# A change to a kernel

A Trainium2 kernel in Tile for eight cores. Each change is traced through the code before it is run; then its result is given, and at the end why.

## The inputs

From the reference program:

~~~python
kernel_name = 'mk_prb_d1_jaxref_r4_88d2cc'
~~~

The reference program's inputs, by name, type and shape, before any split over the cores:

~~~text
L0_attn_x: bfloat16 [16, 512, 256]
L0_attn_Wq: bfloat16 [256, 256]
L0_attn_Wk: bfloat16 [256, 256]
L0_attn_Wv: bfloat16 [256, 256]
L0_attn_Wo: bfloat16 [256, 256]
L0_attn_qn_w: bfloat16 [16]
L0_attn_kn_w: bfloat16 [16]
L0_ffn_centroids: bfloat16 [8, 256]
L0_ffn_ln_g: bfloat16 [256]
L0_ffn_ln_b: bfloat16 [256]
L0_ffn_w1: bfloat16 [8, 256, 1024]
L0_ffn_b1: bfloat16 [8, 1024]
L0_ffn_w2: bfloat16 [8, 1024, 256]
L0_ffn_b2: bfloat16 [8, 256]
~~~

## The kernel

This version passes the check below. Parts that the changes do not touch are left out, as marked.

~~~python
import numpy as np
from statistics import NormalDist
import concourse.bass as bass
import concourse.tile as tile
from concourse import mybir
F32 = mybir.dt.float32
BF16 = mybir.dt.bfloat16
I32 = mybir.dt.int32
ALU = mybir.AluOpType
ACT = mybir.ActivationFunctionType
AX = mybir.AxisListType
GROUPS = [list(range(8))]
SH8 = ("core_a", "core_b", "hbm")
ZS = 33.0
ROUNDS = 3
NS = 24
HALFWIN = 16.0
def input_shard_spec():
    return {
        "L0_ffn_w1": (SH8, None, None),
        "L0_ffn_b1": (SH8, None),
        "L0_ffn_w2": (SH8, None, None),
        "L0_ffn_b2": (SH8, None),
    }
class Plan:
    def __init__(self, nc, t0):
        self.names = {id(nc.vector): "V", id(nc.scalar): "S", id(nc.gpsimd): "G", id(nc.tensor): "T", id(nc.sync): "D"}
        self.t = dict.fromkeys("VSGTD", t0)
        self.acc = {}
        self.pools = {}
        self.order = {}
        self.live = {}
        self.done = set()
        self.lock = None
        self.table = None
    def can_alloc(self, tag):
        o, n = self.order.setdefault(tag, []), self.pools[tag][1]
        return len(o) < n or o[-n] not in self.live
    def alloc(self, tag, shape, dt, name):
        tile = self.pools[tag][0](shape, dt, name)
        o, n = self.order[tag], self.pools[tag][1]
        if len(o) >= n:
            self.acc[tile.tensor.name] = self.acc.get(o[-n], [])
        o.append(tile.tensor.name)
        self.live[tile.tensor.name] = tag
        return tile
    def free(self, tile):
        self.live.pop(tile.tensor.name)
    @staticmethod
    def span(ap):
        off = ap.offset
        if not isinstance(off, int):
            return 0, 1 << 30
        dims = [tuple(d) for d in ap.ap]
        inner = dims[1:]
        if dims[0][0] > 0:
            off %= dims[0][0]
        return off, off + sum(abs(s) * (n - 1) for s, n in inner if isinstance(s, int)) + 1
    def accesses(self, op):
        f, a, k = op
        res = []
        seq = [("out" if i == 0 else "in", v) for i, v in enumerate(a)] + list(k.items())
        for key, v in seq:
            if v is None:
                continue
            if hasattr(v, "ap") and hasattr(v, "axis"):
                v = v.ap
            if hasattr(v, "tensor") and hasattr(v, "ap"):
                lo, hi = self.span(v)
                res.append((v.tensor.name, lo, hi, key in ("out", "accum_out"), v))
        return res
    @staticmethod
    def size(ap):
        n = 1
        for _, c in list(ap.ap)[1:]:
            n *= c
        return n
    def cost(self, eng, op, acc):
        f, a, k = op
        name = f.__name__
        outs = [x[4] for x in acc if x[3]]
        n = max(self.size(x[4]) for x in acc)
        if eng == "D":
            return 0.06, 2.0
        if name == "indirect_dma_start":
            return 0.96, 2.2
        if eng == "T":
            n = self.size(outs[0])
            f32 = any(x[4].dtype == F32 for x in acc if not x[3])
            rows = list(acc[1][4].ap)[0][1]
            return 0.03 + n * 0.00083 * (4 if f32 and name == "matmul" else 1.5 if f32 else 1) * (0.5 if rows == 32 else 1), 0
        if eng == "S":
            c = 0.14 + 0.000746 * n
            fn = str(k["func"])
            tab = "g" if "elu" in fn else "e" if "Copy" not in fn else self.table
            if tab != self.table and self.table:
                c += 1.28
            return c, 0
        fast = all(x[4].dtype == BF16 and "PSUM" not in str(x[4].space) for x in acc if self.size(x[4]) > 8)
        if eng == "G":
            return 0.1 + n * 0.0011, 0
        if fast:
            return 0.07 + n * (0.0003 if name in ("tensor_scalar", "tensor_copy") else 0.00052), 0
        return 0.07 + n * 0.00104, 0
    def ready(self, eng, acc):
        t = 0.0
        for name, lo, hi, wr, _ in acc:
            for l, h, end, e, w in self.acc.get(name, ()):
                if (w or wr) and l < hi and lo < h:
                    t = max(t, end + (0.0 if e == eng == "T" else 0.13 if e == eng else 0.22))
        return t
    def issue(self, eng, op, acc, rdy):
        f, a, k = op
        c, lat = self.cost(eng, op, acc)
        s = max(self.t[eng], rdy)
        self.t[eng] = s + c
        if eng == "S":
            fn = str(k["func"])
            if "Copy" not in fn:
                self.table = "g" if "elu" in fn else "e"
        for name, lo, hi, wr, _ in acc:
            l = self.acc.get(name, [])
            if wr:
                l = [x for x in l if not (lo <= x[0] and x[1] <= hi)]
            if len(l) > 40:
                l = l[-40:]
            self.acc[name] = l + [(lo, hi, s + c + lat, eng, wr)]
        f(*a, **k)
        return s
    def handle(self, v):
        if v[0] == "mark":
            return True, None
        if v[0] == "wait":
            return v[1] in self.done, None
        if v[0] == "alloc":
            return (True, self.alloc(*v[1])) if self.can_alloc(v[1][0]) else (False, None)
# ... lines 137 to 142 left out
    def now(self, gen, marks=None):
        reply = None
        while True:
            try:
                v = gen.send(reply)
            except StopIteration:
                return
            reply = None
            if v[0] == "op":
                v[1][0](*v[1][1], **v[1][2])
            elif v[0] == "call":
                v[1]()
            else:
                ok, reply = self.handle(v)
                assert ok, v
                if v[0] == "mark" and marks is not None:
                    marks -= 1
                    if marks == 0:
                        return
    def run(self, seqs):
        heads = {}
        reply = {}
        seqs = {n: (g, b) for n, g, b in seqs}
        while seqs:
            best = None
            moved = True
            while moved:
                moved = False
                for n in list(seqs):
                    while n in seqs and (n not in heads or heads[n][0] not in ("op", "call")):
                        if n in heads:
                            ok, r = self.handle(heads[n])
                            if not ok:
                                break
                            reply[n] = r
                        moved = True
                        try:
                            v = seqs[n][0].send(reply.pop(n, None))
                        except StopIteration:
                            del seqs[n]
                            heads.pop(n, None)
                            break
                        if v[0] == "op":
                            acc = self.accesses(v[1])
                            eng = self.names[id(v[1][0].__self__)]
                            v = ("op", v[1], eng, acc)
                        heads[n] = v
            for n in seqs:
                v = heads[n]
                if v[0] == "op":
                    _, op, eng, acc = v
                    if eng == "S" and self.lock not in (None, n):
                        continue
                    rdy = self.ready(eng, acc)
                elif v[0] == "call":
                    eng, op, acc = v[2], v, [(x, 0, 1 << 30, False, None) for x in v[3]]
                    rdy = self.ready(eng, acc)
                else:
                    continue
                key = max(self.t[eng], rdy) - seqs[n][1]
                if best is None or key < best[0]:
                    best = (key, n, eng, op, acc, rdy)
            if best is None:
                if not seqs:
                    return
                raise RuntimeError("no sequence can go on: " + str({n: heads[n][:2] for n in seqs}))
            _, n, eng, op, acc, rdy = best
            if op[0] == "call":
                s = max(self.t[eng], rdy)
                self.t[eng] = s + op[5]
                for x in op[4]:
                    self.acc.setdefault(x, []).append((0, 1 << 30, s + op[6], eng, True))
                op[1]()
            else:
                self.issue(eng, op, acc, rdy)
            del heads[n]
def op(f, *a, **k):
    return "op", (f, a, k)
def call(f, eng, reads, writes, dur, lat):
    return "call", f, eng, reads, writes, dur, lat
MARK = ("mark",)
def wait(e):
    return "wait", e
def alloc(*a):
    return "alloc", a
def free(t):
    return "free", t
def kernel(tc, ins, outs):
    nc = tc.nc
    with nc.allow_non_contiguous_dma("small parameter loads"):
        _body(tc, nc, ins, outs)
def _body(tc, nc, ins, outs):
# ... lines 235 to 237 left out
    V, S, G, T = nc.vector, nc.scalar, nc.gpsimd, nc.tensor
# ... lines 239 to 251 left out
    def row(v):
        return np.broadcast_to(np.asarray(v, float).reshape(-1), (128, np.size(v)))
# ... lines 254 to 267 left out
    sc_all = nc.dram_tensor("sc_all", [8, 8, 1024], F32)
    h_all = nc.dram_tensor("h_all", [2, 8, 128, 1024], BF16)
    slot_d = nc.dram_tensor("slot_d", [8448, 1], I32)
    ktok_d = nc.dram_tensor("ktok_d", [8192, 8], F32)
    from contextlib import ExitStack
    with ExitStack() as es:
        P = es.enter_context(tc.sbuf_pool(name="P", bufs=1))
        W = es.enter_context(tc.sbuf_pool(name="W", bufs=2))
# ... lines 276 to 279 left out
        def ptile(shape, dt, name):
            return P.tile(shape, dt, name=name)
        def gps(shape, dt, name):
            return ps_g.tile(shape, dt, name=name, tag="g")
        def cps(shape, dt, name):
            return ps_c.tile(shape, dt, name=name, tag="c")
# ... lines 286 to 299 left out
        def C(n):
            return cst[:, offs[n][0]:offs[n][1]]
# ... lines 302 to 311 left out
        G.tensor_scalar(out=idb[:], in0=iod[:], scalar1=0.0, scalar2=None, op0=ALU.is_equal)
# ... lines 313 to 317 left out
        io256b = ptile([128, 256], BF16, "io256b")
        G.tensor_copy(out=io256b[:], in_=io256[:])
# ... lines 320 to 322 left out
        xnT = ptile([128, 8, 2, 128], BF16, "xnT")
# ... lines 324 to 328 left out
        key = ptile([128, 8, 8], F32, "key")
        kT = ptile([8, 1024], F32, "kT")
        RE = {mybir.EngineType.PE, mybir.EngineType.DVE, mybir.EngineType.Activation}
        def stats(h):
            js = slice(h * 4, h * 4 + 4)
            for j in range(h * 4, h * 4 + 4):
                yield op(V.bn_stats, out=st[:, j, :], in_=xo[:, j, :])
            for j in range(h * 4, h * 4 + 4):
                yield op(V.bn_aggr, out=mv[:, j, :], in_=st[:, j, :])
        def r12(h):
            js = slice(h * 4, h * 4 + 4)
            yield op(S.activation, out=rr[:, 2, js], in_=mv[:, js, 1], func=ACT.Ln, scale=1.0 + 1e-5, bias=eps10[:])
            yield op(S.activation, out=rr[:, 1, js], in_=rr[:, 2, js], func=ACT.Exp, scale=-0.5)
        def xnorm(b):
            for j in range(b * 4, b * 4 + 4):
                yield op(V.tensor_scalar, out=xn[:, j, :], in0=xo[:, j, :], scalar1=mean[:, j:j + 1], scalar2=rr[:, 0, j:j + 1], op0=ALU.subtract, op1=ALU.mult)
        def r1(h):
            js = slice(h * 4, h * 4 + 4)
            yield op(S.activation, out=rr[:, 3, js], in_=mv[:, js, 1], func=ACT.Ln, bias=eps5[:])
            yield op(S.activation, out=rr[:, 0, js], in_=rr[:, 3, js], func=ACT.Exp, scale=-0.5)
        def aps_(shape, dt, name):
            return ps_s.tile(shape, dt, name=name, tag="sp")
        WT = {}
        def wtr(n):
            WT[n] = ptile([128, 2, 256], BF16, "T" + n)
            wps = yield alloc("g", [128, 2, 256], BF16, "wps")
            for a in range(2):
                for k in range(2):
                    yield op(T.transpose, wps[:, k, a * 128:(a + 1) * 128], wraw[n][:, a, k * 128:(k + 1) * 128], idb[:])
            yield op(V.tensor_copy, out=WT[n][:], in_=wps[:])
            yield free(wps)
        qkf = ptile([128, 2], F32, "qkf")
        qw = ptile([128, 1], F32, "qw")
        mq = ptile([128, 2], F32, "mq")
        hsel = ptile([128, 32], BF16, "hsel")
        hexp = ptile([128, 128], BF16, "hexp")
        qh = ptile([128, 2, 1024], BF16, "qh")
        kh = ptile([128, 2, 2, 1024], BF16, "kh")
        R = {}
        def prologue(b):
            bs = slice(b * 512, b * 512 + 512)
            def evac(out, in_):
                if b == 0:
                    return op(S.activation, out=out, in_=in_, func=ACT.Copy)
                else:
                    return op(V.tensor_copy, out=out, in_=in_)
            xps = yield alloc("s", [128, 4, 2, 128], BF16, "xps2")
            for j in range(4):
                for k in range(2):
                    yield op(T.transpose, xps[:, j, k, :], xn[:, b * 4 + j, k * 128:(k + 1) * 128], idb[:])
            yield evac(xnT[:, b * 4:b * 4 + 4], xps[:])
            yield free(xps)
            plan.done.add(("xnT", b))
            yield MARK
            if b == 1:
                yield wait(("qk", 0))
            qk = W.tile([128, 4, 512], BF16, name="qk", bufs=1)
            sq = W.tile([128, 4, 512], BF16, name="sq", tag="sqrs", bufs=1)
            for ni, n in enumerate(["Wk", "Wq"]):
                qps = yield alloc("s", [128, 2, 512], F32, "qps")
                for dt in range(2):
                    for k in range(2):
                        yield op(T.matmul, qps[:, dt, :], lhsT=WT[n][:, k, dt * 128:(dt + 1) * 128], rhs=xnT[:, b * 4:b * 4 + 4, k, :], start=(k == 0), stop=(k == 1))
                yield evac(qk[:, ni * 2:ni * 2 + 2, :], qps[:])
                yield free(qps)
                yield op(V.tensor_tensor, out=sq[:, ni * 2:ni * 2 + 2, :], in0=qk[:, ni * 2:ni * 2 + 2, :], in1=qk[:, ni * 2:ni * 2 + 2, :], op=ALU.mult)
                yield MARK
            msp = yield alloc("g", [128, 512], F32, "msp")
            for i in range(4):
                yield op(T.matmul, msp[32 * i:32 * i + 32, :], lhsT=hsel[:], rhs=sq[:, i, :], start=True, stop=True)
            rl = W.tile([128, 512], F32, name="rl", bufs=1)
            yield op(S.activation, out=rl[:], in_=msp[:], func=ACT.Ln, bias=epsr[:])
            yield free(msp)
            rsq = W.tile([128, 512], BF16, name="rsq", bufs=1)
            yield op(S.activation, out=rsq[:], in_=rl[:], func=ACT.Exp, scale=-0.5)
            yield MARK
            rs = W.tile([128, 4, 512], BF16, name="rs", tag="sqrs", bufs=1)
            for ni in range(2):
                rp = yield alloc("s", [128, 2, 512], F32, "rp")
                for dt in range(2):
                    i = ni * 2 + dt
                    yield op(T.matmul, rp[:, dt, :], lhsT=hexp[32 * i:32 * i + 32, :], rhs=rsq[32 * i:32 * i + 32, :], start=True, stop=True)
                yield evac(rs[:, ni * 2:ni * 2 + 2, :], rp[:])
                yield free(rp)
                if ni == 0:
                    kn = qk[:, 0:2, :]
                    yield op(V.tensor_tensor, out=kn, in0=kn, in1=rs[:, 0:2, :], op=ALU.mult)
                    yield op(V.tensor_scalar, out=kh[:, :, 0, bs], in0=kn, scalar1=mq[:, 0:1], scalar2=None, op0=ALU.mult)
                else:
                    yield op(V.tensor_tensor, out=qh[:, :, bs], in0=qk[:, 2:4, :], in1=rs[:, 2:4, :], op=ALU.mult)
                yield MARK
            yield op(V.tensor_scalar, out=kh[:, :, 1, bs], in0=kn, scalar1=mq[:, 1:2], scalar2=None, op0=ALU.mult)
            plan.done.add(("qk", b))
        def values(b):
            yield wait(("xnT", b))
            for j in range(b * 4, b * 4 + 4, 2):
                vps = yield alloc("g", [128, 2, 256], F32, "vps")
                for i in range(2):
                    for k in range(2):
                        yield op(T.matmul, vps[:, i, :], lhsT=xnT[:, j + i, k, :], rhs=WT["Wv"][:, k, :], start=(k == 0), stop=(k == 1))
                yield op(V.tensor_copy, out=va[:, j:j + 2, :, 0:16], in_=vps[:].rearrange("p j (h d) -> p j h d", d=16))
                yield free(vps)
            plan.done.add(("v", b))
        ons = {}
        probs = {}
        def exponentials(units):
            for b, dt, pr in units:
                yield wait(("qk", b))
                for gg in range(2):
                    probs[b, dt, pr, gg] = []
                    for kt in range(4):
                        sp = yield alloc("s", [128, 2, 512], F32, "sp")
                        for g2 in range(2):
                            g = gg * 2 + g2
                            yield op(T.matmul, sp[:, g2, :], lhsT=kh[32 * g:32 * g + 32, dt, pr, b * 512 + kt * 128:b * 512 + (kt + 1) * 128], rhs=qh[32 * g:32 * g + 32, dt, b * 512:b * 512 + 512], start=True, stop=True)
                        pt = yield alloc("pt", [128, 2, 512], BF16, "pt")
                        yield op(S.activation, out=pt[:], in_=sp[:], func=ACT.Exp)
                        yield free(sp)
                        probs[b, dt, pr, gg].append(pt)
                    plan.done.add(("pt", b, dt, pr, gg))
        def averages(units):
            for b, dt, pr in units:
                yield wait(("v", b))
                if b not in ons:
                    ons[b] = W.tile([128, 4, 256], BF16, name="on")
                for gg in range(2):
                    yield wait(("pt", b, dt, pr, gg))
                    if gg == 0:
                        oacc = yield alloc("o", [128, 4, 4, 17], F32, "oacc")
                    pts = probs[b, dt, pr, gg]
                    for g in (2 * gg, 2 * gg + 1):
                        hd = dt * 8 + 2 * g + pr
                        for qt in range(4):
                            for kt in range(4):
                                yield op(T.matmul, oacc[:, qt, g, :], lhsT=pts[kt][:, g % 2, qt * 128:(qt + 1) * 128], rhs=va[:, b * 4 + kt, hd, :], start=(kt == 0), stop=(kt == 3))
                    for pt in pts:
                        yield free(pt)
                rc = W.tile([128, 4, 4], F32, name="rc")
                yield op(V.reciprocal, out=rc[:], in_=oacc[:, :, :, 16])
                yield op(V.tensor_tensor, out=ons[b][:].rearrange("p q (d g r e) -> p q d g r e", d=2, g=4, r=2)[:, :, dt, :, pr, :], in0=oacc[:, :, :, 0:16], in1=rc[:].unsqueeze(3).to_broadcast([128, 4, 4, 16]), op=ALU.mult)
                yield free(oacc)
                if (dt, pr) == (1, 1):
                    plan.done.add(("on", b))
        def epilogue(b):
            yield wait(("on", b))
            yield wait("xx")
            for qt in range(4):
                j = b * 4 + qt
                tps = yield alloc("g", [128, 2, 128], BF16, "tps")
                for k in range(2):
                    yield op(T.transpose, tps[:, k, :], ons[b][:, qt, k * 128:(k + 1) * 128], idb[:])
                oT = W.tile([128, 2, 128], BF16, name="oT")
                yield op(V.tensor_copy, out=oT[:], in_=tps[:])
                yield free(tps)
                aps = yield alloc("g", [128, 256], F32, "aps")
                for k in range(2):
                    yield op(T.matmul, aps[:], lhsT=oT[:, k, :], rhs=WT["Wo"][:, k, :], start=(k == 0), stop=(k == 1))
                yield op(V.tensor_tensor, out=xx[:, j, :], in0=aps[:], in1=xx[:, j, :], op=ALU.add)
                yield free(aps)
                yield MARK
            plan.done.add(("ep", b))
        trib = ptile([128, 128], BF16, "trib")
        G.tensor_copy(out=trib[:], in_=C("tri"))
# ... lines 492 to 499 left out
        nc.sync.dma_start(out=b1[:], in_=ins["L0_ffn_b1"][0, :].rearrange("(k p) -> p k", p=128))
        b2 = ptile([128, 256], BF16, "b2")
        nc.sync.dma_start(out=b2[:], in_=ins["L0_ffn_b2"][0, :].partition_broadcast(128))
        w1 = ptile([128, 2, 1024], BF16, "w1")
        nc.sync.dma_start(out=w1[:], in_=ins["L0_ffn_w1"][0, :, :].rearrange("(k p) f -> p k f", p=128))
        w2 = ptile([128, 8, 256], BF16, "w2")
        nc.sync.dma_start(out=w2[:], in_=ins["L0_ffn_w2"][0, :, :].rearrange("(k p) f -> p k f", p=128))
        tie_t = ptile([128, 2, 256], F32, "tie_t")
        nc.sync.dma_start(out=tie_t[:].rearrange("p a b -> p (a b)"), in_=tie_d[:, :])
        G.tensor_copy(out=hsel[:], in_=C("hsel"))
        G.tensor_copy(out=hexp[:], in_=C("hexp"))
        xx = ptile([128, 8, 256], F32, "xx")
        K = ptile([128, 8, 64], F32, "K")
        plan = Plan(nc, 25.5)
        plan.pools = {"g": (gps, 2), "c": (cps, 1), "s": (aps_, 2), "o": (lambda s, d, n: ps_o.tile(s, d, name=n), 1), "pt": (lambda s, d, n: W.tile(s, d, name=n, bufs=10), 10)}
        D = ptile([128, 16, 64], F32, "D")
# ... lines 516 to 523 left out
        G.tensor_copy(out=th0[:], in_=C("th0"))
# ... lines 525 to 530 left out
        G.tensor_copy(out=pl[:, :, 0], in_=C("cols")[:, 2:3].to_broadcast([128, 8]))
# ... lines 532 to 535 left out
        G.tensor_copy(out=lngf[:], in_=lng[:])
        G.tensor_copy(out=lnbf[:], in_=lnb[:])
        G.tensor_copy(out=b1f[:], in_=b1[:])
# ... lines 539 to 543 left out
        hinT = ptile([128, 2, 8, 128], BF16, "hinT")
        hT = ptile([128, 8, 1024], BF16, "hT")
        hrow = ptile([128, 8, 256], BF16, "hrow")
        ids = {}
        vp = V.partition_id()
        def gather(i0, i1):
            for i in range(i0, i1):
                yield op(G.indirect_dma_start, out=xg[:, i, :], out_offset=None, in_=x2, in_offset=bass.IndirectOffsetOnAxis(ap=ids[i], axis=0))
# ... lines 552 to 554 left out
        def select():
            th = th0
            for rnd in range(ROUNDS):
                cnt = cnts[rnd]
                prev = D[:, 0, :]
                for e in range(7):
                    al = W.tile([128, 64], F32, name="al", bufs=3)
                    yield op(V.scalar_tensor_tensor, out=al[:], in0=K[:, e, :], scalar=th[:, e:e + 1], in1=prev, op0=ALU.is_lt, op1=ALU.mult, accum_out=cnt[:, e + 1:e + 2])
                    prev = al[:]
                sc2 = W.tile([128, 2, 7], F32, name="sc2")
# ... lines 565 to 571 left out
                if rnd < ROUNDS - 1:
                    th = W.tile([128, 7], F32, name="th")
# ... lines 574 to 584 left out
            rows = ptile([128, 8], F32, "rows")
# ... lines 586 to 588 left out
            yield op(T.matmul, offp[:, 0:8], lhsT=C("tri"), rhs=rows[:], start=True, stop=True)
            yield op(T.matmul, offp[:, 8:16], lhsT=C("ones"), rhs=rows[:], start=True, stop=True)
            offs_t = ptile([128, 16], F32, "offs_t")
            yield op(V.tensor_copy, out=offs_t[:], in_=offp[:, 0:16])
            R["offs_t"] = offs_t
            plan.done.add("offs")
            oo = ptile([128, 2], F32, "oo")
            yield op(V.tensor_scalar, out=oo[:, 0:1], in0=offs_t[:, bass.ds(vp, 1)], scalar1=-2048.0, scalar2=None, op0=ALU.add)
            yield op(V.tensor_tensor, out=own[:], in0=own[:], in1=C("c64"), op=ALU.mult)
            mo = ptile([128, NS], F32, "mo")
            for k in range(NS // 8):
                yield op(V.max, out=mo[:, 8 * k:8 * k + 8], in_=own[:])
                if k < NS // 8 - 1:
                    own2 = W.tile([128, 64], F32, name="own2")
                    yield op(V.match_replace, out=own2[:], in_to_replace=mo[:, 8 * k:8 * k + 8], in_values=own[:], imm_value=0.0)
                    own = own2
            vo = ptile([128, NS], F32, "vo")
            yield op(V.tensor_scalar, out=vo[:], in0=mo[:], scalar1=0.5, scalar2=None, op0=ALU.is_ge)
            osc = ptile([128, NS], F32, "osc")
            yield op(V.scalar_tensor_tensor, out=osc[:], in0=C("ions"), scalar=oo[:, 0:1], in1=vo[:], op0=ALU.add, op1=ALU.mult)
            posi = ptile([128, NS], I32, "posi")
            yield op(V.tensor_scalar, out=posi[:], in0=osc[:], scalar1=2048.0, scalar2=None, op0=ALU.add)
            yield op(V.tensor_scalar, out=posi[:], in0=posi[:], scalar1=127, scalar2=None, op0=ALU.bitwise_and)
            lof = ptile([128, NS], F32, "lof")
            yield op(V.tensor_scalar, out=lof[:], in0=posi[:], scalar1=1.0, scalar2=None, op0=ALU.add)
            hif = ptile([128, NS], F32, "hif")
            yield op(V.scalar_tensor_tensor, out=hif[:], in0=osc[:], scalar=2049.0, in1=lof[:], op0=ALU.add, op1=ALU.subtract)
            co = ptile([128, NS], F32, "co")
            yield op(V.tensor_scalar, out=co[:], in0=mo[:], scalar1=-1.0, scalar2=64.0, op0=ALU.mult, op1=ALU.add)
            oh8 = ptile([128, NS, 8], BF16, "oh8")
            yield op(V.tensor_tensor, out=oh8[:], in0=hif[:].unsqueeze(2).to_broadcast([128, NS, 8]), in1=C("iota8h").unsqueeze(1).to_broadcast([128, NS, 8]), op=ALU.is_equal)
            rhs = ptile([128, NS, 16], BF16, "rhs")
            yield op(V.tensor_scalar, out=rhs[:, :, 0:8], in0=oh8[:], scalar1=C("cols")[:, 2:3], scalar2=None, op0=ALU.mult)
            yield op(V.tensor_tensor, out=rhs[:, :, 8:16], in0=oh8[:], in1=co[:].unsqueeze(2).to_broadcast([128, NS, 8]), op=ALU.mult)
            ohl = ptile([128, NS, 128], BF16, "ohl")
            for c in range(NS):
                yield op(V.tensor_scalar, out=ohl[:, c, :], in0=io256b[:, 0:128], scalar1=lof[:, c:c + 1], scalar2=None, op0=ALU.is_equal)
            yield MARK
            lp = yield alloc("g", [128, 16], F32, "lp")
            for c in range(NS):
                yield op(T.matmul, lp[:], lhsT=ohl[:, c, :], rhs=rhs[:, c, :], start=(c == 0), stop=(c == NS - 1))
            lps = ptile([128, 16], F32, "lps")
            yield op(V.tensor_copy, out=lps[:], in_=lp[:])
            yield free(lp)
            tokf = ptile([128, 8], F32, "tokf")
            yield op(V.scalar_tensor_tensor, out=tokf[:], in0=lps[:, 0:8], scalar=64.0, in1=lps[:, 8:16], op0=ALU.mult, op1=ALU.add)
            toki = ptile([128, 7], I32, "toki")
            yield op(V.tensor_copy, out=toki[:], in_=tokf[:, 0:7])
            ids.update({i: toki[:, i:i + 1] for i in range(7)})
            yield from gather(0, 4)
            plan.done.add("x03")
            U = ptile([128, 7, 64], F32, "U")
            yield op(V.tensor_tensor, out=U[:], in0=D[:, 1:14:2, :], in1=D[:, 2:15:2, :], op=ALU.subtract)
# ... lines 642 to 645 left out
            m8 = ptile([128, 8], F32, "m8")
            yield op(V.max, out=m8[:], in_=amb[:])
            val8 = ptile([128, 8], F32, "val8")
            yield op(V.tensor_scalar, out=val8[:], in0=m8[:], scalar1=0.5, scalar2=0.0, op0=ALU.is_ge, op1=ALU.add, accum_out=namb[:])
            yield MARK
            yield op(T.matmul, offp[:, 16:17], lhsT=C("tri"), rhs=namb[:], start=True, stop=True)
            dv = ptile([128, 8], F32, "dv")
            yield op(V.tensor_copy, out=namb[:], in_=offp[:, 16:17])
# ... lines 654 to 657 left out
            for i in range(8):
                yield op(V.tensor_scalar, out=OHc[:, i, :], in0=io256b[:], scalar1=dv[:, i:i + 1], scalar2=None, op0=ALU.is_equal)
            yield MARK
            pcp = yield alloc("c", [128, 2, 3], F32, "pcp")
# ... lines 662 to 685 left out
        def resolve():
# ... lines 687 to 691 left out
            for e in range(7):
# ... lines 693 to 696 left out
                GT = W.tile([128, 2, 256], BF16, name="GT", bufs=3)
# ... lines 698 to 724 left out
            for t in range(2):
                oh7 = W.tile([128, 128], BF16, name="oh7")
# ... lines 727 to 744 left out
        def rows_definite():
            yield wait("offs")
            offs_t = R["offs_t"]
            M = ptile([128, 8, 64], F32, "M")
# ... lines 749 to 770 left out
        def rows_candidates():
            yield wait("rd")
            yield wait("x7")
            offs_t, pre, sel, cdi = (R[n] for n in ("offs_t", "pre", "sel", "cdi"))
            bc = ptile([128, 8], F32, "bc")
# ... lines 776 to 788 left out
        def prep(i0, i1):
            n = i1 - i0
            yield wait({0: "x03", 4: "x46", 7: "x7"}[i0])
            for i in range(i0, i1):
                yield op(V.bn_stats, out=st2[:, i, :], in_=xg[:, i, :])
                yield op(V.bn_aggr, out=mv2[:, i, :], in_=st2[:, i, :])
            vv = rr2[:, 1, i0:i1]
            yield op(V.tensor_scalar, out=vv, in0=mv2[:, i0:i1, 1], scalar1=1.0 + 1e-5, scalar2=1e-10, op0=ALU.mult, op1=ALU.add)
            yi = W.tile([128, 4], I32, name="yi")
            yield op(V.tensor_scalar, out=yi[:, 0:n], in0=vv.bitcast(I32), scalar1=1, scalar2=None, op0=ALU.logical_shift_right)
            yield op(V.tensor_scalar, out=yi[:, 0:n], in0=yi[:, 0:n], scalar1=-1.0, scalar2=float(0x5F3759DF), op0=ALU.mult, op1=ALU.add)
            y = yi[:].bitcast(F32)[:, 0:n]
            for step in range(3):
                yt = W.tile([128, 4], F32, name="yt")
# ... lines 803 to 805 left out
                y2 = rr2[:, 0, i0:i1] if step == 2 else W.tile([128, 4], F32, name="y2")[:, 0:n]
                yield op(V.tensor_tensor, out=y2, in0=yt[:, 0:n], in1=y, op=ALU.mult)
                y = y2
            for i in range(i0, i1):
                yield op(V.tensor_scalar, out=hn[:, i, :], in0=xg[:, i, :], scalar1=mv2[:, i, 0:1], scalar2=rr2[:, 0, i:i + 1], op0=ALU.subtract, op1=ALU.mult)
            yield MARK
            for k in range(2):
                hps = yield alloc("g", [128, n, 128], BF16, "hps")
                for i in range(i0, i1):
                    yield op(T.transpose, hps[:, i - i0, :], hn[:, i, k * 128:(k + 1) * 128], idb[:])
                yield op(V.tensor_scalar, out=hinT[:, k, i0:i1], in0=hps[:], scalar1=lngf[:, k:k + 1], scalar2=lnbf[:, k:k + 1], op0=ALU.mult, op1=ALU.add)
                yield free(hps)
            plan.done.add(("in", i0))
        def ffn1(i0, i1):
            yield wait(("in", i0))
            for f in range(8):
                fps = yield alloc("g", [128, (i1 - i0) * 128], F32, "fps")
                for k in range(2):
                    yield op(T.matmul, fps[:], lhsT=w1[:, k, f * 128:(f + 1) * 128], rhs=hinT[:, k, i0:i1, :].rearrange("p a b -> p (a b)"), start=(k == 0), stop=(k == 1))
                yield op(S.activation, out=hT[:, f, i0 * 128:i1 * 128], in_=fps[:], func=ACT.Gelu_apprx_tanh, bias=b1f[:, f:f + 1])
                yield free(fps)
            plan.done.add(("hT", i0))
        def ffn2(i0, i1):
            yield wait(("hT", i0))
            for i in range(i0, i1):
                ops = yield alloc("g", [128, 256], F32, "ops")
                for f in range(8):
                    yield op(T.matmul, ops[:], lhsT=hT[:, f, i * 128:(i + 1) * 128], rhs=w2[:, f, :], start=(f == 0), stop=(f == 7))
                yield op(V.tensor_tensor, out=hrow[:, i, :], in0=ops[:], in1=b2[:], op=ALU.add)
                yield free(ops)
        def ret(t):
            with tc.collective(replica_groups=GROUPS, shared_outs=[h_all[t]], sems=1) as cc:
                (recv,) = cc.sems
                inc = cc.remote_dma_broadcast_einops(h_all[t], hrow[:, t * 4:t * 4 + 4, :].rearrange("p j d -> p (j d)"), remote_sem=recv, repeat="R p f -> S R p f")
                cc.wait_inc(recv, inc, acquire=[h_all[t]])
        def start():
            cg = ptile([8, 256], F32, "cg")
            csum = ptile([8, 2], F32, "csum")
            yield op(V.scalar_tensor_tensor, out=cg[:], in0=cen[:], scalar=1.0, in1=g8[:], op0=ALU.mult, op1=ALU.mult, accum_out=csum[:, 0:1])
            yield op(V.tensor_scalar, out=csum[:, 0:1], in0=csum[:, 0:1], scalar1=-1.0 / 256, scalar2=None, op0=ALU.mult)
            yield op(V.tensor_scalar, out=cg[:], in0=cg[:], scalar1=csum[:, 0:1], scalar2=None, op0=ALU.add)
            c3 = ptile([8, 3, 256], BF16, "c3")
# ... lines 848 to 860 left out
            yield op(V.tensor_scalar, out=qw[:], in0=qkf[:, 0:1], scalar1=qkf[:, 1:2], scalar2=0.25, op0=ALU.mult, op1=ALU.mult)
            yield op(V.tensor_scalar, out=mq[:], in0=C("cols")[:, 0:2], scalar1=qw[:], scalar2=None, op0=ALU.mult)
            yield from stats(1)
            yield from r12(0)
            yield from r12(1)
            for h in range(2):
                xps = yield alloc("g", [128, 4, 2, 128], BF16, "xps")
                for j in range(4):
                    for k in range(2):
# ... lines 870 to 904 left out
        def share_keys():
            with tc.collective(replica_groups=GROUPS, shared_outs=[sc_all[:, :, :]], sems=1) as cc:
                (recv,) = cc.sems
                inc = cc.remote_dma_broadcast_einops(sc_all[:, :, :], kT[:], remote_sem=recv, repeat="R p f -> S R p f")
                cc.wait_inc(recv, inc, acquire=[sc_all[:, :, :]])
            for r in range(8):
                eng = nc.sync
                eng.dma_start(out=K[r * 16:(r + 1) * 16], in_=sc_all[r].rearrange("e (n c) -> n e c", c=64))
# ... lines 913 to 916 left out
        def share_out(b):
            with tc.collective(replica_groups=GROUPS, shared_outs=[every[b][:]], sems=1) as cc:
                (recv,) = cc.sems
                inc = cc.remote_dma_broadcast_einops(every[b][:], fo[:, b * 4:b * 4 + 4, :].rearrange("p j d -> p (j d)"), remote_sem=recv, repeat="R p f -> S p R f")
                cc.wait_inc(recv, inc, acquire=[every[b][:]])
        def finish():
            yield wait("ridx")
            yield wait("ret")
            ridx = R["ridx"]
            for b in range(2):
                for j in range(b * 4, b * 4 + 4):
                    yield op(G.indirect_dma_start, out=hb[:, j, :], out_offset=None, in_=h_all[:, :, :, :].rearrange("g r p (j d) -> (g r p j) d", d=256), in_offset=bass.IndirectOffsetOnAxis(ap=ridx[:, j:j + 1], axis=0))
            for b in range(2):
                yield wait(("ep", b))
                for j in range(b * 4, b * 4 + 4):
                    yield op(V.tensor_tensor, out=fo[:, j, :], in0=xx[:, j, :], in1=hb[:, j, :], op=ALU.add)
                yield call(lambda: share_out(b), "G", [fo.tensor.name], [every[b].tensor.name], 1.0, 6.0)
                for hh in range(4):
                    yield op(nc.sync.dma_start, out=o2[b][:, hh * 2:hh * 2 + 2], in_=every[b][:, hh * 2:hh * 2 + 2, :])
        def first_inputs():
            yield from rest0
        def candidate_rows():
            ka = ptile([128, 64, 8], F32, "ka")
            yield op(G.tensor_copy, out=ka[:], in_=K[:].rearrange("p e c -> p c e"))
            yield op(nc.sync.dma_start, out=ktok_d[:, :].rearrange("(p c) e -> p c e", p=128), in_=ka[:])
            plan.done.add("ktok")
        def second_inputs():
            yield from r1(1)
            yield from xnorm(1)
            plan.done.add("xn1")
            yield from prologue(1)
        def value_tiles():
            yield from wtr("Wv")
            yield from values(0)
            yield from values(1)
            yield from wtr("Wo")
        def sums():
            yield wait("xn1")
            for j in range(8):
                yield op(G.tensor_tensor, out=xx[:, j, :], in0=xn[:, j, :], in1=xo[:, j, :], op=ALU.add)
            plan.done.add("xx")
        def choice():
            yield from select()
            yield from resolve()
        def rows():
            yield from rows_definite()
            yield from rows_candidates()
            plan.done.add("ridx")
        def experts_in():
            for i0, i1 in ((0, 4), (4, 7), (7, 8)):
                yield from prep(i0, i1)
        def experts():
            yield wait(("in", 7))
            yield "lock", "experts"
            for i0, i1 in ((0, 4), (4, 7), (7, 8)):
                yield from ffn1(i0, i1)
            yield "lock", None
        def experts_out():
            for i0, i1 in ((0, 4), (4, 7), (7, 8)):
                yield from ffn2(i0, i1)
                if i0 == 0:
                    yield call(lambda: ret(0), "G", [hrow.tensor.name], ["h_all"], 1.0, 8.0)
            yield call(lambda: ret(1), "G", [hrow.tensor.name], ["h_all"], 1.0, 8.0)
            plan.done.add("ret")
        units = [(b, dt, pr) for b in range(2) for dt in range(2) for pr in range(2)]
        with tc.manual_schedule(engines={mybir.EngineType.PE, mybir.EngineType.DVE, mybir.EngineType.Activation}):
            s0 = start()
            plan.now(s0, 1)
            plan.now(stats(0))
            plan.now(r1(0))
            plan.now(xnorm(0))
            plan.now(wtr("Wk"))
            plan.now(wtr("Wq"))
            rest0 = prologue(0)
            plan.now(rest0, 1)
            plan.now(s0, 1)
            plan.now(rest0, 1)
            plan.now(s0, 1)
            plan.now(rest0, 1)
            plan.now(s0, 1)
            plan.acc[K.tensor.name] = [(0, 1 << 30, 33.0, "D", True)]
            plan.run([("choice", choice(), 0.3), ("first", first_inputs(), 0.3), ("exp", exponentials(units), 0.2), ("avg", averages(units), 0.0),
                      ("second", second_inputs(), 0.1), ("values", value_tiles(), 0.05), ("sums", sums(), -0.2), ("ktok", candidate_rows(), 0.0),
                      ("rows", rows(), 0.0), ("in", experts_in(), 0.2), ("experts", experts(), 0.4), ("out", experts_out(), 0.3),
                      ("ep0", epilogue(0), 0.0), ("ep1", epilogue(1), 0.1), ("finish", finish(), 0.1)])
~~~

## The check

Each version is built for the chip and then run in the instruction-level simulator with its race detector on. The run must end, and the outputs must be finite and agree with the reference within bounds. A version can fail by a data race, a semaphore race, a deadlock, NaN or inf, wrong values, a read of memory that it has not written, or a refusal by the build. The simulator fills memory that was never written with NaN and refuses most reads of bytes that still belong to an earlier tile. Tile gives a tile its slot at its first write; tiles of one tag take their slots in the order in which the code first writes them, while other ready work may be reordered; a deadlock over slots is found when the kernel is built.

## Change 1, to the kernel above

~~~diff
--- before.py
+++ after.py
@@ -88,7 +88,9 @@
             n = self.size(outs[0])
             f32 = any(x[4].dtype == F32 for x in acc if not x[3])
             rows = list(acc[1][4].ap)[0][1]
-            return 0.03 + n * 0.00083 * (4 if f32 and name == "matmul" else 1.5 if f32 else 1) * (0.5 if rows == 32 else 1), 0
+            if n >= 256 and not f32 and any(x[0].startswith(("hinT", "hT")) for x in acc):
+                return 0.02 + n * 0.0005, 0
+            return 0.013 + n * 0.00083 * (4 if f32 and name == "matmul" else 1.5 if f32 else 1) * (0.5 if rows == 32 else 1), 0
         if eng == "S":
             c = 0.14 + 0.000746 * n
             fn = str(k["func"])
@@ -98,7 +100,9 @@
             return c, 0
         fast = all(x[4].dtype == BF16 and "PSUM" not in str(x[4].space) for x in acc if self.size(x[4]) > 8)
         if eng == "G":
-            return 0.1 + n * 0.0011, 0
+            return 0.1 + n * (0.0022 if name == "tensor_tensor" else 0.0018), 0
+        if name == "scalar_tensor_tensor":
+            return 0.135 + n * 0.00104, 0
         if fast:
             return 0.07 + n * (0.0003 if name in ("tensor_scalar", "tensor_copy") else 0.00052), 0
         return 0.07 + n * 0.00104, 0
@@ -199,7 +203,10 @@
                     rdy = self.ready(eng, acc)
                 else:
                     continue
-                key = max(self.t[eng], rdy) - seqs[n][1]
+                bonus = seqs[n][1]
+                if isinstance(bonus, dict):
+                    bonus = bonus.get(eng, 0.0)
+                key = max(self.t[eng], rdy) - bonus
                 if best is None or key < best[0]:
                     best = (key, n, eng, op, acc, rdy)
             if best is None:
@@ -372,26 +379,38 @@
                     return op(S.activation, out=out, in_=in_, func=ACT.Copy)
                 else:
                     return op(V.tensor_copy, out=out, in_=in_)
-            xps = yield alloc("s", [128, 4, 2, 128], BF16, "xps2")
+            if b == 0:
+                xps = yield alloc("s", [128, 4, 2, 128], BF16, "xps2")
+            else:
+                xps = yield alloc("g", [128, 4, 2, 128], BF16, "xps2")
             for j in range(4):
                 for k in range(2):
                     yield op(T.transpose, xps[:, j, k, :], xn[:, b * 4 + j, k * 128:(k + 1) * 128], idb[:])
             yield evac(xnT[:, b * 4:b * 4 + 4], xps[:])
+            plan.done.add(("xnT", b))
             yield free(xps)
-            plan.done.add(("xnT", b))
             yield MARK
             if b == 1:
                 yield wait(("qk", 0))
             qk = W.tile([128, 4, 512], BF16, name="qk", bufs=1)
-            sq = W.tile([128, 4, 512], BF16, name="sq", tag="sqrs", bufs=1)
+            sq = W.tile([128, 4, 512], BF16, name="sq", bufs=1)
+            m = 2 if b == 0 else 1
             for ni, n in enumerate(["Wk", "Wq"]):
-                qps = yield alloc("s", [128, 2, 512], F32, "qps")
-                for dt in range(2):
-                    for k in range(2):
-                        yield op(T.matmul, qps[:, dt, :], lhsT=WT[n][:, k, dt * 128:(dt + 1) * 128], rhs=xnT[:, b * 4:b * 4 + 4, k, :], start=(k == 0), stop=(k == 1))
-                yield evac(qk[:, ni * 2:ni * 2 + 2, :], qps[:])
-                yield free(qps)
-                yield op(V.tensor_tensor, out=sq[:, ni * 2:ni * 2 + 2, :], in0=qk[:, ni * 2:ni * 2 + 2, :], in1=qk[:, ni * 2:ni * 2 + 2, :], op=ALU.mult)
+                for d0 in range(0, 2, m):
+                    i0 = ni * 2 + d0
+                    if b == 0:
+                        qps = yield alloc("s", [128, 2, 512], F32, "qps")
+                    else:
+                        qps = yield alloc("g", [128, 1, 512], F32, "qps")
+                    for dt in range(d0, d0 + m):
+                        for k in range(2):
+                            yield op(T.matmul, qps[:, dt - d0, :], lhsT=WT[n][:, k, dt * 128:(dt + 1) * 128], rhs=xnT[:, b * 4:b * 4 + 4, k, :], start=(k == 0), stop=(k == 1))
+                    yield evac(qk[:, i0:i0 + m, :], qps[:])
+                    yield free(qps)
+                if b == 0:
+                    yield op(V.tensor_tensor, out=sq[:, ni * 2:ni * 2 + 2, :], in0=qk[:, ni * 2:ni * 2 + 2, :], in1=qk[:, ni * 2:ni * 2 + 2, :], op=ALU.mult)
+                else:
+                    yield op(G.tensor_tensor, out=sq[:, ni * 2:ni * 2 + 2, :], in0=qk[:, ni * 2:ni * 2 + 2, :], in1=qk[:, ni * 2:ni * 2 + 2, :], op=ALU.mult)
                 yield MARK
             msp = yield alloc("g", [128, 512], F32, "msp")
             for i in range(4):
@@ -402,22 +421,31 @@
             rsq = W.tile([128, 512], BF16, name="rsq", bufs=1)
             yield op(S.activation, out=rsq[:], in_=rl[:], func=ACT.Exp, scale=-0.5)
             yield MARK
-            rs = W.tile([128, 4, 512], BF16, name="rs", tag="sqrs", bufs=1)
+            kn = qk[:, 0:2, :]
             for ni in range(2):
-                rp = yield alloc("s", [128, 2, 512], F32, "rp")
-                for dt in range(2):
-                    i = ni * 2 + dt
-                    yield op(T.matmul, rp[:, dt, :], lhsT=hexp[32 * i:32 * i + 32, :], rhs=rsq[32 * i:32 * i + 32, :], start=True, stop=True)
-                yield evac(rs[:, ni * 2:ni * 2 + 2, :], rp[:])
-                yield free(rp)
-                if ni == 0:
-                    kn = qk[:, 0:2, :]
-                    yield op(V.tensor_tensor, out=kn, in0=kn, in1=rs[:, 0:2, :], op=ALU.mult)
+                for d0 in range(0, 2, m):
+                    i0 = ni * 2 + d0
+                    if b == 0:
+                        rp = yield alloc("s", [128, 2, 512], F32, "rp")
+                    else:
+                        rp = yield alloc("g", [128, 1, 512], F32, "rp")
+                    for dt in range(d0, d0 + m):
+                        i = ni * 2 + dt
+                        yield op(T.matmul, rp[:, dt - d0, :], lhsT=hexp[32 * i:32 * i + 32, :], rhs=rsq[32 * i:32 * i + 32, :], start=True, stop=True)
+                    if ni == 0:
+                        yield op(V.tensor_tensor, out=qk[:, i0:i0 + m, :], in0=qk[:, i0:i0 + m, :], in1=rp[:], op=ALU.mult)
+                    else:
+                        yield op(V.tensor_tensor, out=qh[:, d0:d0 + m, bs], in0=qk[:, i0:i0 + m, :], in1=rp[:], op=ALU.mult)
+                    yield free(rp)
+                if ni == 0 and b == 0:
                     yield op(V.tensor_scalar, out=kh[:, :, 0, bs], in0=kn, scalar1=mq[:, 0:1], scalar2=None, op0=ALU.mult)
-                else:
-                    yield op(V.tensor_tensor, out=qh[:, :, bs], in0=qk[:, 2:4, :], in1=rs[:, 2:4, :], op=ALU.mult)
+                if ni == 0 and b == 1:
+                    yield op(G.tensor_scalar, out=kh[:, :, 0, bs], in0=kn, scalar1=mq[:, 0:1], scalar2=None, op0=ALU.mult)
                 yield MARK
-            yield op(V.tensor_scalar, out=kh[:, :, 1, bs], in0=kn, scalar1=mq[:, 1:2], scalar2=None, op0=ALU.mult)
+            if b == 0:
+                yield op(V.tensor_scalar, out=kh[:, :, 1, bs], in0=kn, scalar1=mq[:, 1:2], scalar2=None, op0=ALU.mult)
+            else:
+                yield op(G.tensor_scalar, out=kh[:, :, 1, bs], in0=kn, scalar1=mq[:, 1:2], scalar2=None, op0=ALU.mult)
             plan.done.add(("qk", b))
         def values(b):
             yield wait(("xnT", b))
@@ -472,6 +500,7 @@
         def epilogue(b):
             yield wait(("on", b))
             yield wait("xx")
+            yield wait("Wo")
             for qt in range(4):
                 j = b * 4 + qt
                 tps = yield alloc("g", [128, 2, 128], BF16, "tps")
@@ -621,8 +650,10 @@
             yield op(V.tensor_scalar, out=rhs[:, :, 0:8], in0=oh8[:], scalar1=C("cols")[:, 2:3], scalar2=None, op0=ALU.mult)
             yield op(V.tensor_tensor, out=rhs[:, :, 8:16], in0=oh8[:], in1=co[:].unsqueeze(2).to_broadcast([128, NS, 8]), op=ALU.mult)
             ohl = ptile([128, NS, 128], BF16, "ohl")
-            for c in range(NS):
-                yield op(V.tensor_scalar, out=ohl[:, c, :], in0=io256b[:, 0:128], scalar1=lof[:, c:c + 1], scalar2=None, op0=ALU.is_equal)
+            lob = ptile([128, NS], BF16, "lob")
+            yield op(V.tensor_copy, out=lob[:], in_=lof[:])
+            for c in range(0, NS, NS // 2):
+                yield op(V.tensor_tensor, out=ohl[:, c:c + NS // 2, :], in0=io256b[:, 0:128].unsqueeze(1).to_broadcast([128, NS // 2, 128]), in1=lob[:, c:c + NS // 2].unsqueeze(2).to_broadcast([128, NS // 2, 128]), op=ALU.is_equal)
             yield MARK
             lp = yield alloc("g", [128, 16], F32, "lp")
             for c in range(NS):
@@ -827,12 +858,12 @@
             plan.done.add(("hT", i0))
         def ffn2(i0, i1):
             yield wait(("hT", i0))
+            ops = yield alloc("c", [128, 2, 256], F32, "ops")
             for i in range(i0, i1):
-                ops = yield alloc("g", [128, 256], F32, "ops")
                 for f in range(8):
-                    yield op(T.matmul, ops[:], lhsT=hT[:, f, i * 128:(i + 1) * 128], rhs=w2[:, f, :], start=(f == 0), stop=(f == 7))
-                yield op(V.tensor_tensor, out=hrow[:, i, :], in0=ops[:], in1=b2[:], op=ALU.add)
-                yield free(ops)
+                    yield op(T.matmul, ops[:, i % 2, :], lhsT=hT[:, f, i * 128:(i + 1) * 128], rhs=w2[:, f, :], start=(f == 0), stop=(f == 7))
+                yield op(V.tensor_tensor, out=hrow[:, i, :], in0=ops[:, i % 2, :], in1=b2[:], op=ALU.add)
+            yield free(ops)
         def ret(t):
             with tc.collective(replica_groups=GROUPS, shared_outs=[h_all[t]], sems=1) as cc:
                 (recv,) = cc.sems
@@ -950,6 +981,7 @@
             yield from values(0)
             yield from values(1)
             yield from wtr("Wo")
+            plan.done.add("Wo")
         def sums():
             yield wait("xn1")
             for j in range(8):
@@ -995,7 +1027,7 @@
             plan.now(rest0, 1)
             plan.now(s0, 1)
             plan.acc[K.tensor.name] = [(0, 1 << 30, 33.0, "D", True)]
-            plan.run([("choice", choice(), 0.3), ("first", first_inputs(), 0.3), ("exp", exponentials(units), 0.2), ("avg", averages(units), 0.0),
-                      ("second", second_inputs(), 0.1), ("values", value_tiles(), 0.05), ("sums", sums(), -0.2), ("ktok", candidate_rows(), 0.0),
-                      ("rows", rows(), 0.0), ("in", experts_in(), 0.2), ("experts", experts(), 0.4), ("out", experts_out(), 0.3),
-                      ("ep0", epilogue(0), 0.0), ("ep1", epilogue(1), 0.1), ("finish", finish(), 0.1)])
+            plan.run([("choice", choice(), 0.5), ("first", first_inputs(), 0.4), ("exp", exponentials(units), 0.3), ("avg", averages(units), {"T": -0.1, "V": 0.35}),
+                      ("second", second_inputs(), 0.2), ("values", value_tiles(), 0.2), ("sums", sums(), -0.3), ("ktok", candidate_rows(), 0.0),
+                      ("rows", rows(), 0.1), ("in", experts_in(), 0.25), ("experts", experts(), 0.5), ("out", experts_out(), 0.4),
+                      ("ep0", epilogue(0), -0.2), ("ep1", epilogue(1), 0.2), ("finish", finish(), 0.1)])
~~~

### Trace

**1. The hunks in order.**
- `cost`, T, G and V branches: new time constants and a `startswith(("hinT", "hT"))` test. No buffer is touched.
- `run`: `seqs[n][1]` may be a dict keyed by engine letter.
- `prologue`, `xps2`: for b=1 it comes from PSUM tag "g" instead of "s". `done.add(("xnT", b))` moves ahead of the `free`.
- `prologue`, `qk`/`sq`: `sq` gets its own tag. `m` is 2 or 1. For b=1, `qps` is `[128, 1, 512]` F32 in "g", and the squares run on G.
- `prologue`, `rs`: removed. V multiplies straight from `rp`; for b=1, `rp` is in "g" and both `kh` writes are on G.
- `epilogue`: `wait("Wo")`. `value_tiles`: `done.add("Wo")`.
- `select`: new `lob`; 24 `tensor_scalar` instructions become two `tensor_tensor`.
- `ffn2`: one `ops` `[128, 2, 256]` F32 in "c" per call, halves picked by `i % 2`.
- `plan.run`: new bonuses, one of them a dict.

**2. Cost and bonus.** Could the dict reach the subtraction? `bonus = bonus.get(eng, 0.0)` runs first. `eng` is "T" or "V" for `averages`, whose ops are matmuls, `reciprocal` and `tensor_tensor`, giving -0.1 or 0.35. `x[0]` in `accesses` is `v.tensor.name`, a string, so `startswith` is valid. These numbers alter only the issue order; Tile derives the semaphores from the issued accesses. A changed order can matter only through allocation, taken up in step 8.

**3. `prologue` trips.** For b=0, m=2: `range(0, 2, 2)` gives d0=0, i0=0 then 2, and `qps[:, dt - d0]` is 0 and 1, as before. For b=1, m=1: ni=0 gives i0=0, 1 and ni=1 gives i0=2, 3, with index `dt - d0` = 0 each time. Destination `qk[:, i0:i0+1, :]` is `[128,1,512]`, matching `qps[:]`. All four rows of `qk` are written before `sq` reads them pair by pair.
Bytes: 512 × 4 = 2048, one bank. `xps2` is 4·2·128·2 = 2048, also one bank; "g" keeps its slot size, since `start` already puts the same shape there as `xps`.
The number of `MARK`s per ni is unchanged (the yield sits outside the d0 loop), so `plan.now(rest0, 1)` stops where it did. Is `("xnT", b)` set too early? The generator resumes past `yield evac` only after `now` or `issue` has called the instruction, so the write is already traced.

**4. Multiplying from PSUM.** `in1=rp[:]` is one PSUM input, with `qk` from SBUF. The Trainium skill's page on PSUM allows VectorE at most one tensor input from there, so the operand is legal. Outputs are bf16 SBUF, so the narrow-write rule for PSUM does not apply. Shapes are `[128,2,512]` or `[128,1,512]` on all three operands; `qh[:, d0:d0+m, bs]` agrees. `kn` covers rows 0:2, and for b=1 both d0 trips precede the G read.
Row tiles: `hexp[32*i:...]` uses a different row group per i. Could two row tiles write one bank together? For b=0 the two targets are two banks of `rp`. For b=1, each i has its own tile. When i=2 reuses the bank of i=0, the V read of i=0 lies between and must finish before the slot is released. `msp` before it is likewise released after its S read. The question closes on the V read, which must finish before the slot is released.

**5. GpSimd operands.** `G.tensor_tensor` reads `qk` and writes `sq`, both SBUF bf16. `G.tensor_scalar` reads `kn` and `mq[:, 0:1]` in SBUF and writes `kh`. No PSUM operand appears, a forbidden thing for that engine. G is outside the `manual_schedule` engine set, so Tile may reorder its ready work. `T.matmul` on `hsel`, and later `exponentials` on `kh`, are traced readers and get waits from Tile. `kh` slices 0 and 1 at `bs` are both issued before `done.add(("qk", b))`. Producer and consumer use the same partitions, and no G instruction reads another G result across cores here.

**6. `sq` slot.** One slot of 4·512·2 = 4096 bytes replaces the shared "sqrs" slot of 4096 bytes. The b=1 `sq` is first written by G; the slot is released by the b=0 `hsel` matmuls, which precede `("qk", 0)`, and b=1 waits for that. No cycle. `lob` adds 48 bytes before padding.

**7. `lob`.** `posi` is masked with 127, `lof` = `posi` + 1, so 1 to 128: integers bf16 holds exactly. Trips are c=0 and c=12, covering 0:12 and 12:24. Both inputs broadcast to `[128,12,128]`, equal to the output slice, and all 24 columns of `ohl` are written before `lp`. `lob` is copied whole first. Values are unchanged.

**8. "g" allocation.** With n=2, `can_alloc` needs the tile two back to be free. Can a holder wait on something that needs "g"? `xps2`, `qps` and `rp` for b=1 are freed after T and V operations only, and b=1 waits on `("qk", 0)` holding nothing. `msp` needs an S operation; if `experts` held the S lock at that point, the next-but-one `fps` would block. That needs `prologue(1)` still unfinished when `("in", 7)` is set, after selection, gathers and `prep`. G at 0.1 + 1024 × 0.0022 ≈ 2.35 µs per square adds little against that, and `msp` existed before. A small scheduling risk remains rather than a shown fault. Plan's live tiles never exceed two, so Tile's free slots suffice even if first writes come in another order.
`epilogue` now waits for "Wo" before allocating. `value_tiles` sets it without depending on an epilogue, so the wait ends, and it guarantees that `WT["Wo"]` exists.

**9. `ops` in "c".** 2·256·4 = 2048 bytes, one bank. Call (0,4) uses halves 0,1,0,1; (4,7) uses 0,1,0; (7,8) uses only 1. Does `start=(f == 0)` on half 1 destroy half 0? The PSUM page says the flag clears written-bits over the bank, not data, and the group on half 0 has ended at f=7. Its half is only read afterwards. Two groups are never open at once, since the f loop completes first.
Does T write half 1 while V reads half 0 of the same bank? That would be a collision on the chip, but Tile orders same-bank accesses of two engines within one tensor, so the later matmul waits for the V add. At i=2, half 0 is overwritten after the i=0 read for the same reason. Cost is overlap, not correctness.
"c" has one slot. The free of `pcp`, and any use of "c" in `resolve` and the row functions, is in left-out lines and cannot be confirmed. `ffn2` itself waits for `("hT", i0)` before allocating and needs only T and V to reach `free(ops)`, so it does not wait while holding the slot.

**10. Weighing.** No printed line shows a fault. Ranked residual risks: the unseen release of "c", then an order that lets `msp` meet the S lock. The riskiest new access is the half-bank `ops` pattern, closed by the completed f loop per half and Tile's same-bank ordering. The forecast is that the version passes.

Verdict before the run: it passes the check (chance of passing: 82 in 100).

### Result

The version passed the check.

## Why change 1 passed

A near version read memory that it had not written, or went out of bounds:

~~~text
concourse.bass_interp.WorkerFailure: Worker process crashed during simulation: 1 (exit code 1), 2 (exit code 1), 3 (exit code 1), 4 (exit code 1), 5 (exit code 1), 6 (exit code 1), 7 (exit code 1), 8 (exit code 1)
Worker 1 raised RuntimeError: Attempt to read data for sbuf tensor TWo_1068 (id: 174) accessed memory that's uninitialized
(The other workers' errors are in this exception's `raised`, and on stderr.)
~~~

From that version to this one (the hunks that bear on the fault; 3 others are left out):

~~~diff
--- before.py
+++ after.py
@@ -498,4 +501,5 @@
             yield wait(("on", b))
             yield wait("xx")
+            yield wait("Wo")
             for qt in range(4):
                 j = b * 4 + qt
@@ -978,4 +982,5 @@
             yield from values(1)
             yield from wtr("Wo")
+            plan.done.add("Wo")
         def sums():
             yield wait("xn1")
~~~

The place most likely to break was the epilogue's read of `rhs=WT["Wo"][:, k, :]`. Its writer is `wtr("Wo")`, the last part of `value_tiles`, and `plan.run` interleaves sequences by modelled time. `wtr` puts the tile into `WT` at its first line, before any write, so the name exists while the bytes do not. A reader traced ahead of `yield op(V.tensor_copy, out=WT[n][:], in_=wps[:])` has no earlier write to depend on.

Epilogue 0 otherwise waits only for `("on", b)` and `"xx"`. `averages` sets the first after `("v", 0)`, and neither implies that Wo was transposed. The passing version adds `yield wait("Wo")` before the loop and `plan.done.add("Wo")` after `wtr("Wo")`. `handle` returns `v[1] in self.done`, so no epilogue matmul is traced before the copy; Tile then orders the pair.

The near version lacks both lines, and its run reports a read of `TWo_1068` as uninitialized. The tile name comes from `"T" + n`. The likely reader is the epilogue matmul, the only printed reader of that tile. The changed bonuses and T cost also alter the order, but guarantee nothing. The deciding rule is from the code: trace order between sequences is the planner's choice, and, slot waits and the S lock aside, only its events enforce an order between them.

On a chip. No chip run of this version is shown, and a pass in the simulator leaves that open.

The trace in hindsight. The forecast was right. Step 8 met the deciding line: the wait "guarantees that `WT["Wo"]` exists". It means written, since `wtr` creates the tile earlier; the trace did not develop that risk, and step 10 named `ops` as riskiest instead. Step 2 is false in "A changed order can matter only through allocation": order also decides whether a read is traced after its write, as the near version shows. Step 3 is false in "All four rows of `qk` are written before `sq` reads them pair by pair": the square for `ni` = 0 is issued before rows 2 and 3 are written; each pair is only written before its own square, which is enough. Step 6's "No cycle", step 7's values and step 9's half-bank pattern are consistent with the pass. The pass settles step 9's doubt about "c", which rested on left-out lines, and step 8's doubt about the S lock, for this schedule only.

To carry over. When a change alters costs or priorities in a planner that chooses the trace order, check for each cross-sequence read that an event set after the producer's write is waited for; a tile's existence under its name does not show that it was written.
